# A change to a kernel

A Trainium2 kernel in raw Bass. Each change is traced through the code before it is run; then its result is given, and at the end why.

## The inputs

The reference program's inputs, by name, type and shape:

~~~text
x: float32 [32, 128, 512]
itok_B_0_7: int32 [32]
itok_B_0_8: int32 [32]
condB_tauraws: float32 [32]
cond_256: float32 [32, 128]
condB_bn2: float32 [32]
cond_1024: float32 [32, 512]
condB_zX: float32 [32]
condB_zY: float32 [32]
condB_zR: float32 [32]
L0_cond_weight: float32 [8, 512, 512]
L0_cond_bias: float32 [8, 512]
L1_cond_W1: float32 [10, 512, 128]
L1_cond_b1: float32 [10, 128]
L1_cond_W2: float32 [10, 128, 512]
L1_cond_b2: float32 [10, 512]
L1_cond_gamma: float32 [10, 512]
L1_cond_beta: float32 [10, 512]
L2_cond_tau_ctx: float32 []
L2_cond_Wg: float32 [512, 1024]
L2_cond_bg: float32 [512]
L2_cond_Wn1: float32 [128, 512]
L2_cond_bn1: float32 [128]
L2_cond_Wsoma: float32 [512, 512]
L2_cond_bsoma: float32 [512]
L2_cond_Wtemp: float32 [512, 512]
L2_cond_btemp: float32 [512]
L2_cond_Wout: float32 [512, 512]
L2_cond_gamma: float32 [512]
L2_cond_beta: float32 [512]
~~~

## The kernel

This version passes the check below. Parts that the changes do not touch are left out, as marked.

~~~python
import concourse.bass as bass
from concourse import mybir
from contextlib import ExitStack
def cond_resid_kernel(nc, x, xt, subject, language, tau, wn2, bn2, blend, zx, zy, zr, l0_w, l0_b,
                      l1_w1, l1_b1, l1_w2, l1_b2, l1_gamma, l1_beta, tau_ctx, wg, cols, wn1,
                      wsoma, wtemp, wout, l2_gamma, l2_beta, out):
    f32, f32r, bf16, i32 = mybir.dt.float32, mybir.dt.float32r, mybir.dt.bfloat16, mybir.dt.int32
    ALU, ACT, AX = mybir.AluOpType, mybir.ActivationFunctionType, mybir.AxisListType
    P = 128
    NB, T, C = x.shape
    NP = NB // 2
    NS = l0_w.shape[0]
    NL, _, H1 = l1_w1.shape
    D = tau.shape[0]
    HN = wn1.shape[1]
    CC = C // P
    W2 = 2 * T
    Q = 8
    NK = T // Q
    KG = P // D
    NG = NK // KG
    QUAD = 32
    EPS = 1e-5
    W_TILES = [(0,), (1, 7), (2, 6), (3, 5), (4,)]
    NT = 2 * len(W_TILES)
    N_ADD = 2 * (Q - 1)
    assert T == P and D == QUAD and C == 512 and H1 == P and HN == P and NL <= QUAD and NS <= QUAD and NB % 2 == 0
    with ExitStack() as ctx:
        def sb(name, shape, dt=f32):
            return ctx.enter_context(nc.sbuf_tensor(name, shape, dt))
        def sem(name):
            return ctx.enter_context(nc.semaphore(name))
# ... lines 33 to 60 left out
        b2_t = b0_t
        ids_sb = sb("ids_sb", [1, 2, NB], i32)
        n_work = 0
        plan = {}
        for name, width in (("u", NG * C), ("acc", CC * W2), ("soma", CC * W2), ("prod", 2 * C), ("nb", C), ("x3", C), ("before", C), ("after", C),
                            ("h1T", W2), ("m", W2),
                            ("tg", 2 * W2), ("mn", 2 * D), ("small", 32), ("x2b", 4 * C),
                            ("xs", 2 * C), ("xT", C), ("actT", C), ("xb", C), ("X2", CC * W2)):
            plan[name] = (n_work, width)
            n_work += width
        work = sb("work", [P, n_work])
        def buf(name):
            o, w = plan[name]
            return work[:, o:o + w]
        u = buf("u").rearrange("p (s c) -> p s c", s=NG)
        x2b = buf("x2b").rearrange("p (h r c) -> p h r c", h=2, r=2)
        acc_q = buf("acc").rearrange("p (a r t) -> p a r t", a=CC, r=2)
        prod = buf("prod").rearrange("p (n c) -> p n c", n=2)
        tn = prod
        temp_q = buf("prod").rearrange("p (r a t) -> p r a t", r=2, a=CC)
        gate = buf("prod").rearrange("p (a t) -> p a t", a=CC)
        soma = buf("soma").rearrange("p (a t) -> p a t", a=CC)
        nb, x3 = buf("nb"), buf("x3")
        before, after = buf("before"), buf("after")
        EVEN, N_SHIFT = P - 16, 6
        slope, fin = after, nb
        h1T, m_q = buf("h1T"), buf("m")
        tg = buf("tg").rearrange("p (n t) -> p n t", n=2)
        amat = buf("tg")
        mn = buf("mn").rearrange("p (r d) -> p r d", r=2)
        xs = buf("xs").rearrange("p (r c) -> p r c", r=2)
        xT = buf("xT").rearrange("p (a t) -> p a t", a=CC)
        actT = buf("actT").rearrange("p (a t) -> p a t", a=CC)
        hT = buf("actT")[:, 0:T]
        xb = buf("xb")
        g_q = buf("X2").rearrange("p (a r t) -> p a r t", a=CC, r=2)
        sm = buf("small")
        st_a, mv_a, rs_a = sm[:, 0:6], sm[:, 8:10], sm[:, 12:14]
        st_c, mv_c, rs_c = sm[:, 16:22], sm[:, 24:26], sm[:, 28:30]
# ... lines 100 to 107 left out
        prep = [0]
        def scratch(width, dt=f32):
            v = work[:, prep[0]:prep[0] + width]
            prep[0] += width
            assert prep[0] <= plan["small"][0]
            return v.bitcast(dt) if dt is not f32 else v
# ... lines 114 to 128 left out
        bank = [ctx.enter_context(nc.psum_tensor(f"bank{i}", [P, C], f32)) for i in range(8)]
        B_A2, B_A1, B_MOD, B_C = bank[0:4]
        GATES = bank[4:8]
# ... lines 132 to 134 left out
        RING = bank[4:6]
        G_ROWS = bank[6:8]
        STATES = ((bank[4], bank[5], bank[6], bank[4]), (bank[5], bank[4], bank[7], bank[5]))
        SPREADS = bank[6:8]
# ... lines 139 to 174 left out
        S = {n: sem(n) for n in names}
        def live(p):
            return 0 <= p < NP
        def past(p, n):
            return p >= n
        STEPS = range(-8, NP + 1)
        MATRICES = [(wg[C:2 * C], wg_r[:, :, CC:2 * CC], 1.0), (wg[0:C], wg_r[:, :, 0:CC], 1.0),
                    (wsoma, wsoma_r, 1.0), (wtemp, wtemp_r, 1.0), (wout, wout_r, 0.5)]
        N_CONST = 9
        N_CONST2 = 3
        N_POOL = 3 + 2
        ADDS = [0] * (NT + 1)
        for n in range(NT):
            ADDS[n + 1] = ADDS[n] + (len(W_TILES[n // 2]) if n >= 2 else 0)
        assert ADDS[NT] == N_ADD
        block = ctx.enter_context(nc.Block())
        @block.sync
        def _(sp):
            with nc.allow_non_contiguous_dma(reason="small constant rows and columns"):
                sp.dma_start(ids_sb[0:1, 0, :], subject.rearrange("(a b) -> a b", a=1)).then_inc(ids_loaded, 16)
                sp.dma_start(ids_sb[0:1, 1, :], language.rearrange("(a b) -> a b", a=1)).then_inc(ids_loaded, 16)
                for dst, src in ((zraw[:, 0], zx), (zraw[:, 1], zy), (zraw[:, 2], zr)):
                    sp.dma_start(dst, src.partition_broadcast(P)).then_inc(const2_loaded, 16)
                sp.wait_ge(ids_loaded, 2 * 16)
                def subject_of(b):
                    return bass.ds(sp.value_load(ids_sb[0:1, 0, b:b + 1], min_val=0, max_val=NS - 1), 1)
                def language_of(b):
                    return bass.ds(sp.value_load(ids_sb[0:1, 1, b:b + 1], min_val=0, max_val=NL - 1), 1)
                def load_w0(p, r, half):
                    b = 2 * p + r
                    if half or b:
                        sp.wait_ge(S["w0hi_ready"], 2 * b + half)
                        sp.wait_ge(S["w0lo_ready"], 2 * b + half)
                    blocks = slice(half * P * CC // 2, (half + 1) * P * CC // 2)
                    sp.dma_start(w0_land[:, :, :], l0_w[subject_of(b), blocks].rearrange("s (a p) c -> p (s a) c", p=P)).then_inc(S["w0_loaded"], 16)
                def load_xT(p, r):
                    b = 2 * p + r
                    if b:
                        sp.wait_ge(S["xhi_ready"], b)
                        sp.wait_ge(S["xlo_ready"], b)
                    sp.dma_start(xT, xt[b:b + 1].rearrange("b p a t -> (b p) a t")).then_inc(S["xT_loaded"], 16)
                def load_x(p, r):
                    b = 2 * p + r
                    if past(p, 1):
                        sp.wait_ge(S["x2b_ready"], b - 1)
                        sp.wait_ge(S["x2T_turned"], b - 1)
                    sp.dma_start(xs[:, r], x[b:b + 1].rearrange("a t c -> (a t) c")).then_inc(S[f"x_loaded_{r}"], 16)
                def load_w1(p, r):
                    b = 2 * p + r
                    if b:
                        sp.wait_ge(S["h_done"], b)
                    sp.dma_start(w1_t[:, :, :], l1_w1[language_of(b)].rearrange("l (a p) h -> p (l a) h", p=P)).then_inc(S["w1_loaded"], 16)
                def load_b0(p, r):
                    b = 2 * p + r
                    if b:
                        sp.wait_ge(S["y_ready"], b)
                    sp.dma_start(b0_t[:, :], l0_b[subject_of(b)].rearrange("l c -> (l c)").partition_broadcast(P)).then_inc(S["b0_loaded"], 16)
                def load_b1(p, r):
                    b = 2 * p + r
                    if b:
                        sp.wait_ge(S["h_ready"], b)
                    sp.dma_start(b1_t[:, r:r + 1], l1_b1[language_of(b)].rearrange("l (h a) -> (l h) a", a=1)).then_inc(S["b1_loaded"], 16)
                def load_b2(p, r):
                    b = 2 * p + r
                    sp.wait_ge(S["xb0_ready"], b + 1)
                    sp.dma_start(b2_t[:, :], l1_b2[language_of(b)].rearrange("l c -> (l c)").partition_broadcast(P)).then_inc(S["b2_loaded"], 16)
                def load_w2(p, r):
                    b = 2 * p + r
                    if b:
                        sp.wait_ge(S["l1_done"], b)
                    sp.dma_start(w2_t[:, :], l1_w2[language_of(b)].rearrange("l h c -> (l h) c")).then_inc(S["w2_loaded"], 16)
                def load_gamma(p, r):
                    b = 2 * p + r
                    if b:
                        sp.wait_ge(S["t1_ready"], b)
                    sp.dma_start(gamma_t[:, :], l1_gamma[language_of(b)].rearrange("l c -> (l c)").partition_broadcast(P)).then_inc(S["gamma_loaded"], 16)
                def load_beta(p, r):
                    b = 2 * p + r
                    if b:
                        sp.wait_ge(S["x2_ready"], b)
                    sp.dma_start(xb, l1_beta[language_of(b)].rearrange("l c -> (l c)").partition_broadcast(P)).then_inc(S["beta_loaded"], 16)
                def shift_rows(p, r):
                    b = 2 * p + r
                    sp.wait_ge(S["x3_ready"], b + 1)
                    if b:
                        sp.wait_ge(S["lap_ready"], b)
                        sp.wait_ge(S["fin_ready"], b)
                    for dst, src in ((before[1:EVEN + 1], x3[0:EVEN]), (before[EVEN + 1:P], x3[EVEN:P - 1]), (before[0:1], x3[1:2]),
                                     (after[0:EVEN], x3[1:EVEN + 1]), (after[EVEN:P - 1], x3[EVEN + 1:P]), (after[P - 1:P], x3[P - 2:P - 1])):
                        sp.dma_start(dst, src).then_inc(S["shifted"], 16)
                def store(p, r):
                    b = 2 * p + r
                    sp.wait_ge(S["fin_ready"], b + 1)
                    sp.dma_start(out[b:b + 1].rearrange("a t c -> (a t) c"), fin).then_inc(S["out_stored"], 16)
                for i in STEPS:
                    if live(i + 2):
                        load_w1(i + 2, 1)
                        load_b0(i + 2, 1)
                    if live(i + 3):
                        load_w0(i + 3, 0, 0)
                        load_xT(i + 3, 0)
                    if live(i + 2):
                        load_beta(i + 2, 1)
                        load_b2(i + 2, 1)
                        load_w2(i + 2, 1)
                        load_b1(i + 2, 1)
                        load_gamma(i + 2, 1)
                    if live(i + 3):
                        load_w0(i + 3, 0, 1)
# ... lines 284 to 286 left out
                    if live(i + 3):
                        load_b0(i + 3, 0)
                    if live(i):
                        shift_rows(i, 0)
                    if live(i + 3):
                        load_x(i + 3, 0)
                        load_xT(i + 3, 1)
                        load_gamma(i + 3, 0)
                        load_b1(i + 3, 0)
                        load_w0(i + 3, 1, 0)
                        load_w1(i + 3, 0)
                        load_beta(i + 3, 0)
                    if live(i):
                        store(i, 0)
                    if live(i + 3):
                        load_b2(i + 3, 0)
                    if live(i):
                        shift_rows(i, 1)
                    if live(i + 3):
# ... lines 306 to 309 left out
        def _(pool):
            g_ = nc.gpsimd
            g_.memset(ident[:, :], 0.0).then_inc(pool_done, 1)
            pool.wait_ge(pool_done, 1)
            g_.affine_select(out=ident[:, :], in_=ident[:, :], compare_op=ALU.not_equal, fill=1.0, base=0,
                             pattern=[[-1, P]], channel_multiplier=1).then_inc(ident_ready, 1)
            g_.iota(e_p, pattern=[[0, 1]], base=0, channel_multiplier=1).then_inc(iota_ready, 1)
            g_.iota(e_decay, pattern=[[Q, NK], [0, D]], base=-1, channel_multiplier=0).then_inc(iota_ready, 1)
            g_.iota(e_spread, pattern=[[0, KG], [1, Q]], base=1, channel_multiplier=0).then_inc(iota_ready, 1)
            g_.iota(e_j, pattern=[[1, Q]], base=0, channel_multiplier=0).then_inc(iota_ready, 1)
            for n, value in enumerate((-0.5, EPS)):
                g_.memset(scal[:, n:n + 1], value).then_inc(pool_done, 1)
            n_done = 3
            def mask_spread():
                pool.wait_ge(raw_decay, 2)
                g_.affine_select(out=spread[:, :, :], in_=spread[:, :, :], compare_op=ALU.is_ge, fill=0.0, base=0,
                                 pattern=[[-D, KG], [0, Q]], channel_multiplier=1).then_inc(pool_done, 1)
                pool.wait_ge(pool_done, n_done + 1)
                g_.affine_select(out=spread[:, :, :], in_=spread[:, :, :], compare_op=ALU.is_ge, fill=0.0, base=D - 1,
                                 pattern=[[D, KG], [0, Q]], channel_multiplier=-1).then_inc(pool_done, 1)
                pool.wait_ge(pool_done, n_done + 2)
            def x_lo(p, r):
                b = 2 * p + r
                pool.wait_ge(S["xhi_ready"], b + 1)
                if 2 * p + r:
                    pool.wait_ge(S["l0_done"], b)
                g_.tensor_tensor(xh[:, 1], xT, xh[:, 0].bitcast(f32), ALU.subtract).then_inc(S["xlo_ready"], 1)
            def x_plus_b0(p, r):
                b = 2 * p + r
                pool.wait_ge(S["b0_loaded"], 16 * (b + 1))
                pool.wait_ge(S[f"x_loaded_{r}"], 16 * (p + 1))
                g_.tensor_tensor(xs[:, r], xs[:, r], b0_t[:, :], ALU.add).then_inc(S["xb0_ready"], 1)
            def x1_plus_b2(p, r):
                b = 2 * p + r
                pool.wait_ge(S["b2_loaded"], 16 * (b + 1))
                pool.wait_ge(S["x1_ready"], b + 1)
                g_.tensor_tensor(b2_t[:, :], b2_t[:, :], xs[:, r], ALU.add).then_inc(S["xb2_ready"], 1)
            def add_terms(p, n):
                pool.wait_ge(S["p_ready"], NT * p + n + 1)
                w, half = n // 2, n % 2
                at_ = 0
                for k_, j in enumerate(W_TILES[w]):
                    width = NK * (Q - j)
                    dst = acc_q[:, 2 * half:2 * half + 2, :, NK * j:T]
                    src = prod[:, n % 2, at_:at_ + 4 * width].rearrange("p (a r t) -> p a r t", a=2, r=2)
                    before = ADDS[n] + k_
                    if before or past(p, 1):
                        pool.wait_ge(S["acc_ready"], N_ADD * p + before)
                    g_.tensor_tensor(dst, dst, src, ALU.add).then_inc(S["acc_ready"], 1)
                    at_ += 4 * width
            def rstd(mv, rs, n, p, r):
                b = 2 * p + r
                pool.wait_ge(S[f"mv{n}_ready"], b + 1)
                if 2 * p + r:
                    pool.wait_ge(S["x2_ready" if n == 1 else "x3_ready"], b)
                g_.tensor_tensor(rs[:, 0:1], mv[:, 1:2], scal[:, 1:2], ALU.add).then_inc(S[f"ve{n}_ready"], 1)
                pool.wait_ge(S[f"ve{n}_ready"], b + 1)
                g_.tensor_tensor(rs[:, 1:2], rs[:, 0:1], scal[:, 0:1], ALU.pow).then_inc(S[f"rs{n}_ready"], 1)
            def x_plus_beta(p, r):
                b = 2 * p + r
                pool.wait_ge(S["beta_loaded"], 16 * (b + 1))
                pool.wait_ge(S["x1_ready"], b + 1)
                g_.tensor_tensor(xb, xb, xs[:, r], ALU.add).then_inc(S["xb_ready"], 1)
            def x2_plus_beta(p, r):
                b = 2 * p + r
                pool.wait_ge(S["x2_ready"], b + 1)
                if past(p, 2):
                    pool.wait_ge(S["x3_ready"], b - 3)
                g_.tensor_tensor(x2b[:, p % 2, r], xs[:, r], beta2[:, :], ALU.add).then_inc(S["x2b_ready"], 1)
            def neighbours(p, r):
                b = 2 * p + r
                pool.wait_ge(S["x3_ready"], b + 1)
                if 2 * p + r:
                    pool.wait_ge(S["out_stored"], 16 * b)
                g_.tensor_tensor(nb[:, 1:C - 1], x3[:, 0:C - 2], x3[:, 2:C], ALU.add).then_inc(S["nb_ready"], 1)
                g_.tensor_tensor(nb[:, 0:C:C - 1], x3[:, 1:C - 1:C - 3], x3[:, 1:C - 1:C - 3], ALU.add).then_inc(S["nbe_ready"], 1)
            def row_neighbours(p, r):
                b = 2 * p + r
                pool.wait_ge(S["shifted"], N_SHIFT * 16 * (b + 1))
                g_.tensor_tensor(before, before, after, ALU.add).then_inc(S["rows_ready"], 1)
            def quadratic(p, r):
                b = 2 * p + r
                pool.wait_ge(S["slope_ready"], b + 1)
                g_.tensor_tensor(after, slope, x3, ALU.mult).then_inc(S["quad_ready"], 1)
            for i in STEPS:
                if live(i + 2):
                    x1_plus_b2(i + 2, 0)
                if live(i - 1):
                    neighbours(i - 1, 1)
                if i == -2:
                    mask_spread()
                if live(i + 2):
                    x_lo(i + 2, 1)
                if live(i - 1):
                    row_neighbours(i - 1, 1)
                if live(i + 2):
                    rstd(mv_a, rs_a, 1, i + 2, 0)
                    x_plus_b0(i + 2, 1)
                if live(i - 1):
                    quadratic(i - 1, 1)
                if live(i + 2):
                    x_plus_beta(i + 2, 1)
                    x1_plus_b2(i + 2, 1)
                if live(i + 3):
                    x_lo(i + 3, 0)
                if live(i + 1):
                    add_terms(i + 1, 2)
                    add_terms(i + 1, 3)
                    add_terms(i + 1, 4)
                if live(i):
# ... lines 420 to 423 left out
                    add_terms(i + 1, 7)
                    add_terms(i + 1, 8)
                    add_terms(i + 1, 9)
                if i == -2:
                    pool.wait_ge(const_loaded, N_CONST * 16)
                if live(i + 2):
                    x2_plus_beta(i + 2, 0)
                    rstd(mv_a, rs_a, 1, i + 2, 1)
                if live(i):
                    row_neighbours(i, 0)
                    rstd(mv_c, rs_c, 2, i, 1)
                    neighbours(i, 0)
                    quadratic(i, 0)
                if live(i + 3):
                    x_plus_b0(i + 3, 0)
                if live(i + 2):
                    x2_plus_beta(i + 2, 1)
                if live(i + 3):
                    x_plus_beta(i + 3, 0)
        @block.scalar
        def _(act):
            a_ = nc.scalar
            with nc.allow_non_contiguous_dma(reason="small constant rows"):
                def load_matrix(n):
                    act.dma_start(raw[:, n % 2], MATRICES[n][0].rearrange("(a p) c -> p a c", p=P)).then_inc(raw_loaded[n], 16)
                def one(dst, src):
                    act.dma_start(dst, src).then_inc(const_loaded, 16)
                one(cols_t[:, :], cols)
                one(bl_raw[0:D, :], blend)
                one(lnat[:, 0:D], tau.partition_broadcast(P))
                one(lnat[:, D + 1:D + 2], tau_ctx.partition_broadcast(P))
                one(wn2_raw, wn2)
                for dst, src in ((lnat[:, D:D + 1], tau), (bn2_c[:, :], bn2)):
                    one(dst, src.partition_broadcast(KG).rearrange("k (d a) -> k d a", a=1))
                one(gamma2[:, :], l2_gamma.partition_broadcast(P))
                one(beta2[:, :], l2_beta.partition_broadcast(P))
                act.dma_start(wn1_raw, wn1.rearrange("(a p) h -> p a h", p=P)).then_inc(wn1_loaded, 16)
            def hi_parts(n):
                act.wait_ge(raw_loaded[n], 16)
                _, parts, factor = MATRICES[n]
                for a in range(CC):
                    a_.activation(parts[:, 0, a], raw[:, n % 2, a], ACT.Copy, scale=factor).then_inc(hi_made, 1)
            def w0_hi(p, r, half):
                b = 2 * p + r
                act.wait_ge(S["w0_loaded"], 32 * b + 16 * half + 16)
                if 2 * p + r:
                    act.wait_ge(S["l0_done"], b)
                a_.activation(w0_r[:, 0, half * CC // 2:(half + 1) * CC // 2], w0_land[:, :, :], ACT.Copy).then_inc(S["w0hi_ready"], 1)
            def x_hi(p, r):
                b = 2 * p + r
                act.wait_ge(S["xT_loaded"], 16 * (b + 1))
                if 2 * p + r:
                    act.wait_ge(S["l0_done"], b)
                a_.activation(xh[:, 0], xT, ACT.Copy).then_inc(S["xhi_ready"], 1)
            def x1_turned(p, r):
                b = 2 * p + r
                act.wait_ge(S["x1T_turned"], b + 1)
                if 2 * p + r:
                    act.wait_ge(S["l1_done"], b)
                a_.activation(actT, B_A1[:, :].rearrange("p (a t) -> p a t", a=CC), ACT.Copy).then_inc(S["x1T_ready"], 1)
            def relu(p, r):
                b = 2 * p + r
                act.wait_ge(S["h_done"], b + 1)
                act.wait_ge(S["b1_loaded"], 16 * (b + 1))
                a_.activation(hT, hT_ps, ACT.Relu, bias=b1_t[:, r:r + 1]).then_inc(S["h_ready"], 1)
            def x2_hi(p, r):
                b = 2 * p + r
                act.wait_ge(S["x2T_turned"], b + 1)
                if past(p, 1) and r == 0:
                    act.wait_ge(S["soma_done"], CC * p)
                a_.activation(x2h[:, 0, :, r * T:(r + 1) * T], B_A1[:, :].rearrange("p (a t) -> p a t", a=CC), ACT.Copy).then_inc(S["x2hi_ready"], 1)
            def x2_turned(p, r):
                b = 2 * p + r
                act.wait_ge(S["x2lo_ready"], b + 1)
                if past(p, 1) and r == 0:
                    act.wait_ge(S["p_ready"], NT * p)
                    act.wait_ge(S["g_turned"], 2 * p)
                a_.activation(g_q[:, :, r].rearrange("p a (q k) -> p a q k", q=Q),
                              B_A1[:, :].rearrange("p (a k q) -> p a q k", a=CC, q=Q), ACT.Copy).then_inc(S["x2T_ready"], 1)
            def mod_hidden(p):
                act.wait_ge(S["h1_done"], p + 1)
                a_.activation(h1T, h1T_ps, ACT.Gelu, bias=bn1_c).then_inc(S["h1_ready"], 1)
            def mod_tanh(p):
                act.wait_ge(S["mod_done"], p + 1)
                if past(p, 1):
                    act.wait_ge(S["ms_ready"], p)
                    act.wait_ge(S["mn_turned"], p)
                a_.activation(m_q.rearrange("p (r q k) -> p r q k", r=2, q=Q),
                              mt_ps.rearrange("p (r k q) -> p r q k", r=2, q=Q), ACT.Tanh,
                              bias=bn2_c[:, :], scale=0.5).then_inc(S["mt_ready"], 1)
            def mod_scaled(p):
                act.wait_ge(S["mt_ready"], p + 1)
                a_.activation(m_q, m_q, ACT.Copy, scale=0.25, bias=0.5).then_inc(S["m_ready"], 1)
            def mod_on_lo_rows(p):
                act.wait_ge(S["m_ready"], p + 1)
                if past(p, 1):
                    act.wait_ge(S["state_done"], NG * 2 * p)
                a_.activation(msh, m_q, ACT.Copy, scale=lo_rows[:, :]).then_inc(S["msh_ready"], 1)
            def mod_rows(p):
                act.wait_ge(S["mn_turned"], p + 1)
                if past(p, 1):
                    act.wait_ge(S["amat_ready"], 2 * p)
                a_.activation(mn, mn_ps[:, :, 0:D], ACT.Copy).then_inc(S["mn_ready"], 1)
            def wg_tanh(p, a):
                act.wait_ge(S["wg_done"], CC * p + a + 1)
                if a >= 2:
                    act.wait_ge(S["gT_ready"], CC * p + a - 1)
                elif past(p, 1):
                    act.wait_ge(S["amatlo_ready"], 2 * p)
                a_.activation(tg[:, a % 2].rearrange("p (r q k) -> p r q k", r=2, q=Q),
                              GATES[a][:, 0:W2].rearrange("p (r k q) -> p r q k", r=2, q=Q), ACT.Tanh,
                              bias=bg_c[:, a:a + 1], scale=0.5).then_inc(S["tg_ready"], 1)
            def g_hi(p, r):
                act.wait_ge(S["g_turned"], 2 * p + r + 1)
                if 2 * p + r:
                    act.wait_ge(S["state_done"], NG * (2 * p + r))
                a_.activation(gh[:, 0], G_ROWS[r][:, :], ACT.Copy).then_inc(S["ghi_ready"], 1)
            def amat_hi(p, r):
                act.wait_ge(S["amat_ready"], 2 * p + r + 1)
                if 2 * p + r:
                    act.wait_ge(S["state_done"], NG * (2 * p + r))
                a_.activation(amath[:, 0], amat, ACT.Copy).then_inc(S["amathi_ready"], 1)
            def soma_gelu(p, a):
                act.wait_ge(S["soma_done"], CC * p + a + 1)
                if past(p, 1):
                    act.wait_ge(S["sg_ready"], CC * (p - 1) + a + 1)
                a_.activation(soma[:, a], GATES[a][:, 0:W2], ACT.Gelu, bias=bsoma_c[:, a:a + 1]).then_inc(S["soma_ready"], 1)
            def tn_copy(p, r):
                b = 2 * p + r
                act.wait_ge(S["spread_done"], NG * (b + 1))
                if r == 0:
                    act.wait_ge(S["acc_ready"], N_ADD * (p + 1))
                a_.activation(tn[:, r], SPREADS[r][:, :], ACT.Copy).then_inc(S["tn_ready"], 1)
            def t_hi(p, r):
                b = 2 * p + r
                act.wait_ge(S["temp_ready"], b + 1)
                if r == 0 and past(p, 1):
                    act.wait_ge(S["out_done"], b)
                a_.activation(th[:, 0, :, r], temp_q[:, r], ACT.Copy).then_inc(S["thi_ready"], 1)
            def gate_tanh(p, a):
                act.wait_ge(S["gate_done"], CC * p + a + 1)
                a_.activation(gate[:, a].rearrange("p (r k q) -> p r k q", r=2, q=Q),
                              GATES[a][:, 0:W2].rearrange("p (r q k) -> p r k q", r=2, q=Q), ACT.Tanh,
                              bias=btemp_c[:, a:a + 1], scale=0.5).then_inc(S["gate_ready"], 1)
            def sg_hi(p, half):
                act.wait_ge(S["sg_ready"], CC * p + 2 * half + 2)
                act.wait_ge(S["gate_done"], CC * (p + 1))
                blocks = slice(2 * half, 2 * half + 2)
                a_.activation(sgh[:, 0, blocks].rearrange("p a r t -> p a (r t)"), gate[:, blocks], ACT.Copy).then_inc(S["sghi_ready"], 1)
            def slopes(p, r):
                b = 2 * p + r
                act.wait_ge(S["x3_ready"], b + 1)
                act.wait_ge(S["rows_ready"], b + 1)
                a_.activation(slope, x3, ACT.Identity, scale=zt[:, b, 3:4], bias=zt[:, b, 0:1]).then_inc(S["slope_ready"], 1)
            def logs():
                act.wait_ge(const_loaded, N_CONST * 16)
                a_.activation(lnat2, lnat, ACT.Abs).then_inc(achain, 1)
                act.wait_ge(achain, 1)
                a_.activation(lnat2, lnat2, ACT.Exp, scale=-1.0).then_inc(achain, 1)
                act.wait_ge(achain, 2)
                a_.activation(lnat2, lnat2, ACT.Ln, bias=1.0).then_inc(achain, 1)
            def exps():
                act.wait_ge(blend_shift, 1)
                a_.activation(bl_t, bl_t, ACT.Exp).then_inc(blend_exp, 1)
                act.wait_ge(expo_ready, 1)
                a_.activation(decay[:, :, :], decay[:, :, :], ACT.Exp).then_inc(raw_decay, 1)
                a_.activation(spread[:, :, :], e_spread_f, ACT.Exp, scale=lnat[:, D:D + 1]).then_inc(raw_decay, 1)
                a_.activation(alpha_j, e_j_f, ACT.Exp, scale=lnat[:, D:D + 1]).then_inc(achain, 1)
                a_.activation(alpha_ctx, lnat[:, D + 1:D + 2], ACT.Exp).then_inc(achain, 1)
            def mod_weights():
                act.wait_ge(wn1_loaded, 16)
                a_.activation(wn1_r[:, 0], wn1_raw, ACT.Copy).then_inc(wn_made, 1)
                a_.activation(wn2_t[:, :].rearrange("p (r d) -> p r d", r=KG), wn2_raw.unsqueeze(1).to_broadcast([P, KG, D]), ACT.Copy).then_inc(wn_made, 1)
            def vj_hi_parts(distances):
                act.wait_ge(blend_copied, 1)
                for j in distances:
                    a_.activation(vj[:, j], blend_n[:, :], ACT.Copy, scale=alpha_j[:, j:j + 1]).then_inc(vj_hi, 1)
            def next_matrix(n):
                act.wait_ge(lo_made, CC * (n - 1))
                act.dma_start(raw[:, n % 2], MATRICES[n][0].rearrange("(a p) c -> p a c", p=P)).then_inc(raw_loaded[n], 16)
# ... lines 604 to 714 left out
        def _(dve):
            v_ = nc.vector
            done = [0]
            def link(ins):
                ins.then_inc(dchain, 1)
                done[0] += 1
                dve.wait_ge(dchain, done[0])
            def lo_parts(n):
                _, parts, factor = MATRICES[n]
                for a in range(CC):
                    dve.wait_ge(hi_made, CC * n + a + 1)
                    v_.scalar_tensor_tensor(parts[:, 1, a], raw[:, n % 2, a], factor, parts[:, 0, a].bitcast(f32),
                                            ALU.mult, ALU.subtract).then_inc(lo_made, 1)
            def w0_lo(p, r, half):
                b = 2 * p + r
                dve.wait_ge(S["w0hi_ready"], 2 * b + half + 1)
                blocks = slice(half * CC // 2, (half + 1) * CC // 2)
                v_.tensor_tensor(w0_r[:, 1, blocks], w0_land[:, :, :], w0_r[:, 0, blocks].bitcast(f32), ALU.subtract).then_inc(S["w0lo_ready"], 1)
            def low_rows():
                for r in range(KG):
                    link(v_.memset(lo_rows[r * D:(r + 1) * D, :], float(r % 2)))
            def lap_factors():
                dve.wait_ge(const2_loaded, N_CONST2 * 16)
                link(v_.tensor_scalar(zt[:, :, 0], zraw[:, 2], 1.0, None, ALU.add))
                link(v_.scalar_tensor_tensor(zt[:, :, 0], zraw[:, 0], -2.0, zt[:, :, 0], ALU.mult, ALU.add))
                link(v_.scalar_tensor_tensor(zt[:, :, 0], zraw[:, 1], -2.0, zt[:, :, 0], ALU.mult, ALU.add))
                link(v_.tensor_copy(zt[:, :, 1], zraw[:, 1]))
                link(v_.tensor_copy(zt[:, :, 2], zraw[:, 0]))
                v_.tensor_scalar(zt[:, :, 3], zraw[:, 2], -1.0, None, ALU.mult).then_inc(zt_ready, 1)
            def exponents():
                dve.wait_ge(iota_ready, 4)
# ... lines 746 to 765 left out
            def blend_shifted():
                dve.wait_ge(blend_turned, 1)
                bl_ps = bank[6][:, 0:CC * D].rearrange("p (a d) -> p a d", a=CC)
                link(v_.tensor_reduce(out=bl_m, in_=bl_ps, op=ALU.max, axis=AX.X))
                v_.tensor_tensor(bl_t, bl_ps, bl_m.unsqueeze(2).to_broadcast([P, CC, D]), ALU.subtract).then_inc(blend_shift, 1)
            def blend_softmax():
                dve.wait_ge(blend_exp, 1)
                link(v_.tensor_reduce(out=bl_m, in_=bl_t, op=ALU.add, axis=AX.X))
                link(v_.reciprocal(bl_m, bl_m))
                for r in range(KG):
                    v_.tensor_tensor(bl_rep[:, :, r], bl_t, bl_m.unsqueeze(2).to_broadcast([P, CC, D]), ALU.mult).then_inc(blend_soft, 1)
            def decays():
                link(v_.memset(ctx_decay[:, :, :], 1.0))
# ... lines 779 to 786 left out
            def mod_weights():
                dve.wait_ge(wn_made, 1)
                v_.tensor_tensor(wn1_r[:, 1], wn1_raw, wn1_r[:, 0].bitcast(f32), ALU.subtract).then_inc(wn_lo_made, 1)
            def vj_lo_parts(distances):
                lows = slice(P // 2, P)
                for j in distances:
                    dve.wait_ge(vj_hi, j + 1)
                    v_.scalar_tensor_tensor(vj[lows, j], blend_n[lows, :], alpha_j[lows, j:j + 1], vj[lows, j].bitcast(f32),
                                            ALU.mult, ALU.subtract).then_inc(vj_lo, 1)
            def x1_row(p, r):
                b = 2 * p + r
                dve.wait_ge(S["l0_done"], b + 1)
                dve.wait_ge(S["xb0_ready"], b + 1)
                v_.tensor_tensor(xs[:, r], B_A2[:, :], xs[:, r], ALU.add).then_inc(S["x1_ready"], 1)
            def y_row(p, r):
                b = 2 * p + r
                dve.wait_ge(S["l1_done"], b + 1)
                dve.wait_ge(S["xb_ready"], b + 1)
                dve.wait_ge(S["xb2_ready"], b + 1)
                v_.tensor_tensor(xs[:, r], B_A2[:, :], b2_t[:, :], ALU.add).then_inc(S["y_ready"], 1)
            def y_stats(p, r):
                b = 2 * p + r
                dve.wait_ge(S["y_ready"], b + 1)
                v_.bn_stats(st_a, xs[:, r]).then_inc(S["st1_ready"], 1)
            def y_aggregate(p, r):
                b = 2 * p + r
                dve.wait_ge(S["st1_ready"], b + 1)
                v_.bn_aggr(mv_a, st_a).then_inc(S["mv1_ready"], 1)
            def centred(p, r):
                b = 2 * p + r
                dve.wait_ge(S["mv1_ready"], b + 1)
                dve.wait_ge(S["gamma_loaded"], 16 * (b + 1))
                v_.scalar_tensor_tensor(xs[:, r], xs[:, r], mv_a[:, 0:1], gamma_t[:, :], ALU.subtract, ALU.mult).then_inc(S["t1_ready"], 1)
            def x2_row(p, r):
                b = 2 * p + r
                dve.wait_ge(S["t1_ready"], b + 1)
                dve.wait_ge(S["rs1_ready"], b + 1)
                v_.scalar_tensor_tensor(xs[:, r], xs[:, r], rs_a[:, 1:2], xb, ALU.mult, ALU.add).then_inc(S["x2_ready"], 1)
            def x2_lo(p, r):
                b = 2 * p + r
                dve.wait_ge(S["x2hi_ready"], b + 1)
                cols_ = slice(r * T, (r + 1) * T)
                v_.tensor_tensor(x2h[:, 1, :, cols_], B_A1[:, :].rearrange("p (a t) -> p a t", a=CC),
                                 x2h[:, 0, :, cols_].bitcast(f32), ALU.subtract).then_inc(S["x2lo_ready"], 1)
            def ctx_sums(p, a):
                dve.wait_ge(S["z2_done"], CC * p + a + 1)
                v_.tensor_tensor_scan(GATES[a][:, 0:W2], ctx_decay[:, :, :].rearrange("p r t -> p (r t)"), GATES[a][:, 0:W2], 0.0,
                                      ALU.mult, ALU.add).then_inc(S["z2_summed"], 1)
            def mod_split(p):
                dve.wait_ge(S["msh_ready"], p + 1)
                if past(p, 1):
                    dve.wait_ge(S["w_done"], NT * p)
                v_.tensor_tensor(ms[:, :, :].rearrange("p r t -> p (r t)"), m_q,
                                 msh.bitcast(f32), ALU.subtract).then_inc(S["ms_ready"], 1)
            def gated(p, a):
                dve.wait_ge(S["tg_ready"], CC * p + a + 1)
                if a == 0:
                    dve.wait_ge(S["x2T_ready"], 2 * (p + 1))
                g_a = g_q[:, a].rearrange("p r t -> p (r t)")
                v_.scalar_tensor_tensor(g_a, tg[:, a % 2], 1.0, g_a, ALU.add, ALU.mult).then_inc(S["gT_ready"], 1)
            def state_weights(p, r):
                dve.wait_ge(S["mn_ready"], p + 1)
                if r:
                    dve.wait_ge(S["amathi_ready"], 2 * p + 1)
                    dve.wait_ge(S["amatlo_ready"], 2 * p + 1)
                else:
                    dve.wait_ge(S["gT_ready"], CC * (p + 1))
                v_.tensor_tensor(amat.rearrange("p (k d) -> p k d", d=D), decay[:, :, :],
                                 mn[:, r].unsqueeze(1).to_broadcast([P, NK, D]), ALU.mult).then_inc(S["amat_ready"], 1)
            def state_weights_lo(p, r):
                dve.wait_ge(S["amathi_ready"], 2 * p + r + 1)
                v_.tensor_tensor(amath[:, 1], amat, amath[:, 0].bitcast(f32), ALU.subtract).then_inc(S["amatlo_ready"], 1)
            def g_lo(p, r):
                dve.wait_ge(S["ghi_ready"], 2 * p + r + 1)
                v_.tensor_tensor(gh[:, 1], G_ROWS[r][:, :], gh[:, 0].bitcast(f32), ALU.subtract).then_inc(S["glo_ready"], 1)
            def chunk_terms(p, n):
                w, half = n // 2, n % 2
                if n < 2:
                    dve.wait_ge(S["gT_ready"], CC * p + 2 * half + 2)
                dve.wait_ge(S["w_done"], NT * p + n + 1)
                if 2 <= n < 4 and past(p, 1):
                    dve.wait_ge(S["sghi_ready"], 2 * p)
                if n >= 4:
                    dve.wait_ge(S["acc_ready"], N_ADD * p + ADDS[n - 1])
                at_ = 0
                for j in W_TILES[w]:
                    width = NK * (Q - j)
                    src = RING[n % 2][:, at_:at_ + 4 * width].rearrange("p (a r t) -> p a r t", a=2, r=2)
                    if n < 2:
                        dst = acc_q[:, 2 * half:2 * half + 2]
                    else:
                        dst = prod[:, n % 2, at_:at_ + 4 * width].rearrange("p (a r t) -> p a r t", a=2, r=2)
                    ins = v_.tensor_tensor(dst, src, g_q[:, 2 * half:2 * half + 2, :, 0:width], ALU.mult)
                    at_ += 4 * width
                ins.then_inc(S["p_ready"], 1)
            def blend_state(p, r, s_):
                b = 2 * p + r
                dve.wait_ge(S["state_done"], NG * b + s_ + 1)
                if s_ == 0 and (r or past(p, 1)):
                    dve.wait_ge(S["spread_done"], NG * b)
                v_.tensor_tensor(u[:, s_], STATES[r][s_][:, :], blend_n[:, :], ALU.mult).then_inc(S["u_ready"], 1)
            def temporal(p, r):
                b = 2 * p + r
                dve.wait_ge(S["tn_turned"], b + 1)
                if r == 0:
                    dve.wait_ge(S["acc_ready"], N_ADD * (p + 1))
                v_.tensor_tensor(temp_q[:, r].rearrange("p a (q k) -> p a q k", q=Q),
                                 B_C[:, :].rearrange("p (a k q) -> p a q k", a=CC, q=Q),
                                 acc_q[:, :, r].rearrange("p a (q k) -> p a q k", q=Q), ALU.add).then_inc(S["temp_ready"], 1)
            def temporal_lo(p, r):
                b = 2 * p + r
                dve.wait_ge(S["thi_ready"], b + 1)
                v_.tensor_tensor(th[:, 1, :, r], temp_q[:, r], th[:, 0, :, r].bitcast(f32), ALU.subtract).then_inc(S["tlo_ready"], 1)
            def soma_gate(p, a):
                dve.wait_ge(S["gate_ready"], CC * p + a + 1)
                v_.scalar_tensor_tensor(gate[:, a], gate[:, a], 1.0, soma[:, a], ALU.add, ALU.mult).then_inc(S["sg_ready"], 1)
            def soma_gate_lo(p, half):
                dve.wait_ge(S["sghi_ready"], 2 * p + half + 1)
                blocks = slice(2 * half, 2 * half + 2)
                v_.tensor_tensor(sgh[:, 1, blocks].rearrange("p a r t -> p a (r t)"), gate[:, blocks],
                                 sgh[:, 0, blocks].rearrange("p a r t -> p a (r t)").bitcast(f32), ALU.subtract).then_inc(S["sglo_ready"], 1)
            def out_stats(p, r):
                b = 2 * p + r
                dve.wait_ge(S["out_done"], b + 1)
                v_.bn_stats(st_c, B_C[:, :]).then_inc(S["st2_ready"], 1)
            def out_aggregate(p, r):
                b = 2 * p + r
                dve.wait_ge(S["st2_ready"], b + 1)
                v_.bn_aggr(mv_c, st_c).then_inc(S["mv2_ready"], 1)
            def out_centred(p, r):
                b = 2 * p + r
                dve.wait_ge(S["mv2_ready"], b + 1)
                if b:
                    dve.wait_ge(S["quad_ready"], b)
                    dve.wait_ge(S["nbe_ready"], b)
                v_.scalar_tensor_tensor(x3, B_C[:, :], mv_c[:, 0:1], gamma2[:, :], ALU.subtract, ALU.mult).then_inc(S["n2_ready"], 1)
            def x3_row(p, r):
                b = 2 * p + r
                dve.wait_ge(S["n2_ready"], b + 1)
                dve.wait_ge(S["rs2_ready"], b + 1)
                v_.scalar_tensor_tensor(x3, x3, rs_c[:, 1:2], x2b[:, p % 2, r], ALU.mult, ALU.add).then_inc(S["x3_ready"], 1)
            def final_sum(p, r):
                b = 2 * p + r
                dve.wait_ge(S["quad_ready"], b + 1)
                dve.wait_ge(S["nb_ready"], b + 1)
                dve.wait_ge(S["nbe_ready"], b + 1)
                v_.scalar_tensor_tensor(nb, nb, zt[:, b, 2:3], after, ALU.mult, ALU.add).then_inc(S["lap_ready"], 1)
            def final(p, r):
                b = 2 * p + r
                dve.wait_ge(S["lap_ready"], b + 1)
                dve.wait_ge(S["rows_ready"], b + 1)
                v_.scalar_tensor_tensor(fin, before, zt[:, b, 1:2], nb, ALU.mult, ALU.add).then_inc(S["fin_ready"], 1)
            low_rows()
            for i in STEPS:
                if live(i + 1):
                    ctx_sums(i + 1, 3)
                if live(i):
                    soma_gate_lo(i, 1)
                if live(i + 2):
                    x2_row(i + 2, 0)
                if i == -1:
                    lo_parts(4)
                if live(i - 1):
                    final_sum(i - 1, 1)
                    final(i - 1, 1)
                if live(i + 1):
                    gated(i + 1, 1)
                if live(i + 3):
                    w0_lo(i + 3, 0, 0)
                if live(i + 2):
                    x1_row(i + 2, 1)
                if live(i + 1):
                    gated(i + 1, 2)
# ... lines 960 to 1019 left out
                    x2_row(i + 2, 1)
                if i == -2:
                    mod_weights()
                if live(i + 1):
                    blend_state(i + 1, 1, 0)
                    blend_state(i + 1, 1, 1)
                    blend_state(i + 1, 1, 2)
                if i == -3:
                    blend_softmax()
                if live(i + 1):
                    blend_state(i + 1, 1, 3)
                if live(i):
                    out_centred(i, 1)
                if live(i + 2):
                    x2_lo(i + 2, 1)
                if i == -3:
                    lo_parts(0)
                if live(i + 3):
                    x1_row(i + 3, 0)
                if i == 0:
                    dve.wait_ge(zt_ready, 1)
                if live(i):
                    final_sum(i, 0)
                if live(i + 1):
                    temporal(i + 1, 0)
                if live(i):
                    final(i, 0)
                if live(i + 1):
                    temporal(i + 1, 1)
                    temporal_lo(i + 1, 0)
                if i == -2:
                    lo_parts(3)
# ... lines 1052 to 1093 left out
        def _(pe):
            mm = nc.tensor.matmul
            def turn(dst, src):
                for a in range(CC):
                    ins = nc.tensor.transpose(dst[:, a * P:(a + 1) * P], src[:, a * P:(a + 1) * P], ident[:, :])
                return ins
            def rows_times(dst, act, weight, blocks, start, stop):
                for a in blocks:
                    for x_part, w_part in ((0, 0), (0, 1), (1, 0)):
                        ins = mm(dst, act[:, x_part, a], weight[:, w_part, a],
                                 start=(start and a == 0 and x_part + w_part == 0), stop=(stop and a == CC - 1 and x_part == 1))
                return ins
            def cols_times(dst, weight, act, first_block, o, onto=False):
                for a in range(CC):
                    for w_part, x_part in ((0, 0), (0, 1), (1, 0)):
                        ins = mm(dst, weight[:, w_part, first_block + a, o * P:(o + 1) * P], act[:, x_part, a],
                                 start=(not onto and a + w_part + x_part == 0), stop=(a == CC - 1 and w_part == 1),
                                 skip_group_check=onto)
                return ins
# ... lines 1113 to 1126 left out
            def x1_turn(p, r):
                b = 2 * p + r
                pe.wait_ge(S["x1_ready"], b + 1)
                if r:
                    pe.wait_ge(S["x1T_ready"], b)
                elif past(p, 1):
                    pe.wait_ge(S["x2T_ready"], b)
                turn(B_A1, xs[:, r]).then_inc(S["x1T_turned"], 1)
            def hidden(p, r):
                b = 2 * p + r
                pe.wait_ge(S["x1T_ready"], b + 1)
                pe.wait_ge(S["w1_loaded"], 16 * (b + 1))
                for a in range(CC):
                    ins = mm(hT_ps, w1_t[:, a], actT[:, a], start=(a == 0), stop=(a == CC - 1))
                ins.then_inc(S["h_done"], 1)
            def adapter(p, r):
                b = 2 * p + r
                pe.wait_ge(S["h_ready"], b + 1)
                pe.wait_ge(S["w2_loaded"], 16 * (b + 1))
                mm(B_A2[:, :], hT, w2_t[:, :], start=True, stop=True).then_inc(S["l1_done"], 1)
            def x2_turn(p, r):
                b = 2 * p + r
                pe.wait_ge(S["x2_ready"], b + 1)
                if r:
                    pe.wait_ge(S["x2T_ready"], b)
                else:
                    pe.wait_ge(S["h_ready"], b + 2)
                turn(B_A1, xs[:, r]).then_inc(S["x2T_turned"], 1)
            def mod_hidden(p):
                pe.wait_ge(S["x2hi_ready"], 2 * p + 2)
                pe.wait_ge(S["x2lo_ready"], 2 * p + 2)
                if past(p, 1):
                    pe.wait_ge(S["mn_ready"], p)
                cols_times(h1T_ps, wn1_r, x2h, 0, 0).then_inc(S["h1_done"], 1)
            def mod(p):
                pe.wait_ge(S["h1_ready"], p + 1)
                mm(mt_ps, wn2_t[:, :], h1T, start=True, stop=True).then_inc(S["mod_done"], 1)
            def mod_turn(p):
                pe.wait_ge(S["m_ready"], p + 1)
                for r in range(2):
                    ins = nc.tensor.transpose(mn_ps[:, r], m_q[:, r * T:(r + 1) * T], ident[:, :])
                ins.then_inc(S["mn_turned"], 1)
            def gate_ctx(p, a):
                if past(p, 1):
                    pe.wait_ge(S["gate_ready"], CC * (p - 1) + a + 1)
                cols_times(GATES[a][:, 0:W2], wg_r, x2h, CC, a).then_inc(S["z2_done"], 1)
            def gate_x(p, a):
                pe.wait_ge(S["z2_summed"], CC * p + a + 1)
                cols_times(GATES[a][:, 0:W2], wg_r, x2h, 0, a, onto=True).then_inc(S["wg_done"], 1)
            def soma_part(p, a):
                pe.wait_ge(S["tg_ready"], CC * p + a + 1)
                cols_times(GATES[a][:, 0:W2], wsoma_r, x2h, 0, a).then_inc(S["soma_done"], 1)
            def gate_part(p, a):
                if a == 0:
                    pe.wait_ge(S["thi_ready"], 2 * p + 2)
                    pe.wait_ge(S["tlo_ready"], 2 * p + 2)
                cols_times(GATES[a][:, 0:W2], wtemp_r, th_cols, 0, a).then_inc(S["gate_done"], 1)
# ... lines 1184 to 1199 left out
            def g_turn(p, r):
                pe.wait_ge(S["gT_ready"], CC * (p + 1))
                pe.wait_ge(S["soma_ready"], CC * p + 2 + r + 1)
                for a in range(CC):
                    ins = nc.tensor.transpose(G_ROWS[r][:, a * P:(a + 1) * P], g_q[:, a, r], ident[:, :])
                ins.then_inc(S["g_turned"], 1)
# ... lines 1206 to 1225 left out
            def spread_states(p, r):
                b = 2 * p + r
                pe.wait_ge(S["u_ready"], NG * (b + 1))
                for s_ in range(NG):
                    ins = mm(SPREADS[r][s_ * QUAD:(s_ + 1) * QUAD, :], spread[:, :, :].rearrange("p k q -> p (k q)"), u[:, s_],
                             start=True, stop=True, tile_position=(0, s_ * QUAD))
                    ins.then_inc(S["spread_done"], 1)
            def tn_turn(p, r):
                b = 2 * p + r
                pe.wait_ge(S["tn_ready"], b + 1)
                if r:
                    pe.wait_ge(S["temp_ready"], b)
                elif past(p, 1):
                    pe.wait_ge(S["n2_ready"], b)
                turn(B_C, tn[:, r]).then_inc(S["tn_turned"], 1)
            def project(p, r):
                b = 2 * p + r
                pe.wait_ge(S["sglo_ready"], 2 * p + 2)
                if r:
                    pe.wait_ge(S["n2_ready"], b)
                rows_times(B_C[:, :], sgh[:, :, :, r], wout_r, range(CC), True, True).then_inc(S["out_done"], 1)
# ... lines 1247 to 1251 left out
            def blend_rows():
                pe.wait_ge(blend_soft, KG)
                for a in range(CC):
                    ins = nc.tensor.transpose(bank[7][:, a * P:(a + 1) * P], bl_rep[:, a].rearrange("p r d -> p (r d)"), ident[:, :])
                ins.then_inc(blend_back, 1)
            FRONT, BACK = (0, 1), (2, 3)
# ... lines 1258 to 1365 left out
_INS = ["x", "xT", "itok_B_0_7", "itok_B_0_8", "condB_tauraws", "cond_256", "condB_bn2", "cond_1024", "condB_zX",
# ... lines 1367 to 1369 left out
_IN_OUT = {"L0_cond_weight", "L2_cond_Wg", "L2_cond_Wn1", "cond_256", "L2_cond_Wsoma", "L2_cond_Wtemp", "L2_cond_Wout"}
def kernel(**inputs):
# ... lines 1372 to 1382 left out
    for name in _INS:
# ... lines 1384 to 1389 left out
        args.append(nc.dram_tensor(f"in_{name}", a.shape, mybir.dt.from_np(a.dtype), kind="ExternalInput").ap())
    shape = arrays["in_x"].shape
    args.append(nc.dram_tensor("out_0", shape, mybir.dt.float32, kind="ExternalOutput").ap())
# ... lines 1393 to 1396 left out
~~~

## The check

Each version is built for the chip and then run in the instruction-level simulator with its race detector on. The run must end, and the outputs must be finite and agree with the reference within bounds. A version can fail by a data race, a semaphore race, a deadlock, NaN or inf, wrong values, a read of memory that it has not written, or a refusal by the build. The simulator fills memory that was never written with NaN and refuses most reads of bytes that still belong to an earlier tile.

## Change 1, to the kernel above

~~~diff
--- before.py
+++ after.py
@@ -383,14 +383,6 @@
                     pool.wait_ge(S["out_stored"], 16 * b)
                 g_.tensor_tensor(nb[:, 1:C - 1], x3[:, 0:C - 2], x3[:, 2:C], ALU.add).then_inc(S["nb_ready"], 1)
                 g_.tensor_tensor(nb[:, 0:C:C - 1], x3[:, 1:C - 1:C - 3], x3[:, 1:C - 1:C - 3], ALU.add).then_inc(S["nbe_ready"], 1)
-            def row_neighbours(p, r):
-                b = 2 * p + r
-                pool.wait_ge(S["shifted"], N_SHIFT * 16 * (b + 1))
-                g_.tensor_tensor(before, before, after, ALU.add).then_inc(S["rows_ready"], 1)
-            def quadratic(p, r):
-                b = 2 * p + r
-                pool.wait_ge(S["slope_ready"], b + 1)
-                g_.tensor_tensor(after, slope, x3, ALU.mult).then_inc(S["quad_ready"], 1)
             for i in STEPS:
                 if live(i + 2):
                     x1_plus_b2(i + 2, 0)
@@ -400,14 +392,8 @@
                     mask_spread()
                 if live(i + 2):
                     x_lo(i + 2, 1)
-                if live(i - 1):
-                    row_neighbours(i - 1, 1)
-                if live(i + 2):
                     rstd(mv_a, rs_a, 1, i + 2, 0)
                     x_plus_b0(i + 2, 1)
-                if live(i - 1):
-                    quadratic(i - 1, 1)
-                if live(i + 2):
                     x_plus_beta(i + 2, 1)
                     x1_plus_b2(i + 2, 1)
                 if live(i + 3):
@@ -430,10 +416,8 @@
                     x2_plus_beta(i + 2, 0)
                     rstd(mv_a, rs_a, 1, i + 2, 1)
                 if live(i):
-                    row_neighbours(i, 0)
                     rstd(mv_c, rs_c, 2, i, 1)
                     neighbours(i, 0)
-                    quadratic(i, 0)
                 if live(i + 3):
                     x_plus_b0(i + 3, 0)
                 if live(i + 2):
@@ -925,6 +909,14 @@
                 dve.wait_ge(S["n2_ready"], b + 1)
                 dve.wait_ge(S["rs2_ready"], b + 1)
                 v_.scalar_tensor_tensor(x3, x3, rs_c[:, 1:2], x2b[:, p % 2, r], ALU.mult, ALU.add).then_inc(S["x3_ready"], 1)
+            def row_neighbours(p, r):
+                b = 2 * p + r
+                dve.wait_ge(S["shifted"], N_SHIFT * 16 * (b + 1))
+                v_.tensor_tensor(before, before, after, ALU.add).then_inc(S["rows_ready"], 1)
+            def quadratic(p, r):
+                b = 2 * p + r
+                dve.wait_ge(S["slope_ready"], b + 1)
+                v_.tensor_tensor(after, slope, x3, ALU.mult).then_inc(S["quad_ready"], 1)
             def final_sum(p, r):
                 b = 2 * p + r
                 dve.wait_ge(S["quad_ready"], b + 1)
@@ -942,11 +934,14 @@
                     ctx_sums(i + 1, 3)
                 if live(i):
                     soma_gate_lo(i, 1)
+                if live(i - 1):
+                    row_neighbours(i - 1, 1)
                 if live(i + 2):
                     x2_row(i + 2, 0)
                 if i == -1:
                     lo_parts(4)
                 if live(i - 1):
+                    quadratic(i - 1, 1)
                     final_sum(i - 1, 1)
                     final(i - 1, 1)
                 if live(i + 1):
@@ -1026,6 +1021,8 @@
                     blend_state(i + 1, 1, 2)
                 if i == -3:
                     blend_softmax()
+                if live(i):
+                    row_neighbours(i, 0)
                 if live(i + 1):
                     blend_state(i + 1, 1, 3)
                 if live(i):
@@ -1039,6 +1036,7 @@
                 if i == 0:
                     dve.wait_ge(zt_ready, 1)
                 if live(i):
+                    quadratic(i, 0)
                     final_sum(i, 0)
                 if live(i + 1):
                     temporal(i + 1, 0)
~~~

### Trace

1. The diff in order.
   - Pool definitions: `row_neighbours` and `quadratic` leave Pool. They touch `before`, `after`/`slope`, `x3`, `shifted`, `slope_ready`, `rows_ready` and `quad_ready`.
   - Pool loop, first part: the two calls for (i-1,1) go, and the `live(i + 2)` blocks merge.
   - Pool loop, second part: the two calls for (i,0) go.
   - Vector definitions: both functions return with `dve.wait_ge` and `v_.tensor_tensor`; shapes and semaphores are unchanged.
   - Vector loop head: `row_neighbours(i - 1, 1)` goes before `x2_row(i + 2, 0)`, and `quadratic(i - 1, 1)` before `final_sum(i - 1, 1)`.
   - Vector loop, later: `row_neighbours(i, 0)` goes between `blend_state(i + 1, 1, 2)` and `blend_state(i + 1, 1, 3)`.
   - Vector loop, later still: `quadratic(i, 0)` goes just before `final_sum(i, 0)`.

2. Removed Pool blocks. The waits that go are `shifted` >= 96*(b+1) and `slope_ready` >= b+1. Did the remaining Pool code lean on them? `neighbours` waits for `x3_ready` and `out_stored` itself, and `rstd` waits for `mv2_ready` and `x3_ready`. `x2_plus_beta` and `x_plus_b0` carry their own waits too. Each printed neighbour orders its own operands, so nothing is lost there.

3. Operand legality on Vector. `before`, `after` and `x3` are [128, 512] fp32 slices of the SBUF tensor `work`, all starting at partition 0. The Trainium skill's VectorE page allows two SBUF inputs and warns only when they start in different quadrants. Both instructions are legal.

4. Bytes read by `row_neighbours`. Is some row unwritten? With EVEN = 112, the DMAs fill `before` rows 1..112, 113..127 and 0, and `after` rows 0..111, 112..126 and 127. All six increments of 16 are awaited: 96 for b=0, 192 for b=1. The next `shift_rows` waits for `lap_ready` and `fin_ready`, which follow the last reads of both buffers. This closes.

5. Bytes read by `quadratic`. `slopes` on Scalar waits for `x3_ready` and `rows_ready` >= b+1, writes `slope` (which is `after`), and increments `slope_ready`; `quadratic` then overwrites `after` in place. `final_sum` waits for `quad_ready` >= b+1 although it now shares the engine. The Vector page warns that issue order alone does not make a read-after-write safe, and this wait supplies the ordering. No race appears.

6. Placement for (i-1,1). At i=1 the queue holds `row_neighbours(0,1)`, `x2_row(3-...)` guarded by `live(i + 2)`, then `quadratic(0,1)` and `final_sum(0,1)`. `quadratic` needs `slopes(0,1)`, which needs rows_ready = 2, already supplied above it. The exact Scalar placement of `slopes` lies in left-out lines. Within the printed Vector order there is no self-wait here.

7. Placement for (i,0). Does anything between `row_neighbours(i, 0)` and `quadratic(i, 0)` need the latter? The printed Vector order is `row_neighbours(i, 0)`, `blend_state(i + 1, 1, 3)`, `out_centred(i, 1)`, `x2_lo(i + 2, 1)`, `x1_row(i + 3, 0)`, `quadratic(i, 0)`, `final_sum(i, 0)`. `out_centred` has `if b: dve.wait_ge(S["quad_ready"], b)`.
   - At i=0, `out_centred(0, 1)` has b = 1 and waits for quad_ready >= 1.
   - No earlier call exists: `quadratic(i - 1, 1)` is guarded by `live(i - 1)`, false at i=0. The increments so far are 0.
   - The first increment comes from `quadratic(0, 0)`, which stands below that wait on the same queue.

   In the old version Pool supplied this increment independently, after `slopes(0,0)`, so the wait could be met.

8. Could another increment satisfy it? The only printed increment of `quad_ready` is in `quadratic`, whose Pool definition is gone. The Pool page section and the left-out Pool lines cannot call a name no longer defined there. The wait belongs to the Vector instruction stream; the Trainium skill describes VectorE's queue as strict FIFO. `quadratic(0, 0)` therefore cannot pass `out_centred(0, 1)`.

9. A middle trip, i=1, would have the same shape: `out_centred(1, 1)` has b=3, earlier calls give (0,0) and (0,1), two increments, and the third is below. On the last trip, i = NP-1, b = 2NP-1 against 2NP-2 increments. Every trip is short by one.

10. Consequences. With Vector stopped at i=0, `final_sum(0, 0)` and `final(0, 0)` never run, so `fin_ready` stays at 0 and `store(0, 0)` on the sync queue never starts. No earlier race, unwritten read or illegal operand was found in the changed lines. The self-wait on `quad_ready` depends on no schedule, so the forecast is a hang at the first live pair, in `out_centred(0, 1)`.

Verdict before the run: it deadlocks (chance of passing: 2 in 100).

### Result

The version deadlocked.

~~~text
DeadlockException: Deadlock detected!
simulate(): machine quiescent with 16 timeline(s) still parked — deadlock:
  Core 0: DVE waits for an instruction of its own.
  Core 0: DVE is stuck at I-9031 (EventSemaphore, just before kernel.py:906): quad_ready (Sem217) is 0 and must be >= 1. DVE I-9040 (TensorTensor, kernel.py:919) would add 1, but comes 6 instructions after this wait, on the same engine; 31 more instructions would add to it.
  Core 0: SP is stuck at I-1071 (DMACopy, kernel.py:268): fin_ready (Sem219) is 0 and must be >= 1. DVE I-9050 (TensorScalarPtr, kernel.py:930) would add 1, but comes 12 instructions after I-9031, where DVE is stuck; 31 more instructions would add to it.
  Core 0: PE is stuck at I
~~~

## Trying a fix

Step 7 found it: DVE's wait at I-9031 needs `quad_ready` >= 1, but I-9040, `quadratic(0, 0)`, comes later; SP's `fin_ready` wait follows; PE's entry is cut. A repair must issue `quadratic(i, 0)` before `out_centred(i, 1)`; directly before leaves `blend_state(i + 1, 1, 3)` ahead.

~~~diff
--- before.py
+++ after.py
@@ -1027,4 +1027,5 @@
                     blend_state(i + 1, 1, 3)
                 if live(i):
+                    quadratic(i, 0)
                     out_centred(i, 1)
                 if live(i + 2):
@@ -1037,5 +1038,4 @@
                     dve.wait_ge(zt_ready, 1)
                 if live(i):
-                    quadratic(i, 0)
                     final_sum(i, 0)
                 if live(i + 1):
~~~

The increment now precedes the wait on every trip, and the wait still keeps `out_centred(i, 1)` from overwriting `x3` early. The new stop at `slope_ready` needs `slopes(i, 0)`, which the old Pool `quadratic` also needed before `out_centred(i, 1)` could start, so a new cycle is unlikely. The remaining risk is in left-out lines: where `slopes` and `out_centred(i, 0)` stand, and a second fault that the hang hid. Chance of passing: 90 in 100.

The patched version passed the check.

The run confirms the order: with `quadratic(i, 0)` directly before `out_centred(i, 1)` the check passes; the patched version was not run on a chip. It cures the fault, and both functions stay on Vector. The forecast's remark on `slopes` and `out_centred(i, 0)` rested on left-out lines; the run shows no fault there.

## Why change 1 failed

The deciding rule is that an engine does not pass its own unmet wait; the Trainium skill's PSUM page calls VectorE's queue strict FIFO. Before the change the same wait was safe because `quadratic(i, 0)` ran on Pool's separate queue. A chip would likely hang too: the skill's page on hangs lists unsatisfiable waits as a cause. The failing version was not run on a chip.

The trace in hindsight. The forecast of the trace was right, and step 7 decided it. Step 9's shortfall recounts correctly: 3 against 2 at i=1, and 2NP-1 against 2NP-2 at the end.

Step 6's "`x2_row(3-...)`" is garbled; at i=1 the call is `x2_row(3, 0)`. Step 7's "The printed Vector order is" omits `dve.wait_ge(zt_ready, 1)`, which at i=0 stands between `x1_row` and `quadratic`; the cycle is met before it.

Step 6 left the Scalar placement of `slopes` open, and step 8 could count only the printed increments of `quad_ready`. The message bears step 8 out for this wait by naming the DVE supplier. The patched version passed, so where `slopes` stands closes no cycle in that order; its exact place is still not shown.

To carry over. When an instruction that increments a semaphore moves to the engine that waits for that semaphore, check for each trip that every increment which the wait needs, and which only its own engine supplies, stands before it on that queue; a separate queue may have been what allowed the later position.
